# A change to a kernel

A Trainium2 kernel in raw Bass. Each change is traced through the code before it is run; then its result is given, and at the end why.

## The inputs

The reference program's inputs, by name, type and shape:

~~~text
x: float32 [8, 1024, 128]
adj: int32 [8, 1024, 1024]
L0_gnn_W: float32 [256, 128]
L0_gnn_b: float32 [128]
L1_gnn_Wqkv: float32 [384, 128]
L1_gnn_bqkv: float32 [384]
L1_gnn_Wo: float32 [128, 128]
L1_gnn_bo: float32 [128]
L1_gnn_ln1_g: float32 [128]
L1_gnn_ln1_b: float32 [128]
L1_gnn_W1: float32 [512, 128]
L1_gnn_b1: float32 [512]
L1_gnn_W2: float32 [128, 512]
L1_gnn_b2: float32 [128]
L1_gnn_ln2_g: float32 [128]
L1_gnn_ln2_b: float32 [128]
~~~

## The kernel

This version passes the check below. Parts that the changes do not touch are left out, as marked.

~~~python
import concourse.bass as bass
from concourse import mybir
from contextlib import ExitStack
fp32 = mybir.dt.float32
bf16 = mybir.dt.bfloat16
fp16 = mybir.dt.float16
i32 = mybir.dt.int32
fp8 = mybir.dt.float8e5
ALU = mybir.AluOpType
ACT = mybir.ActivationFunctionType
AX = mybir.AxisListType
B, N, C = 8, 1024, 128
P = 128
T = N // P
HALF = N // 2
TH = T // 2
S = 25
LW = 32
DEST, COUNT = 25, 26
HEADS, D = 8, 16
DFF = 4 * C
FC = DFF // P
EPS = 1e-5
SCALE = 1.0 / D ** 0.5
MASKED = -float(2 ** 100)
GROUP = 4
SPAN = P // GROUP
VW = D + 1
UNITS = 4
STEPS = UNITS * T
SAFE = 60.0 / SCALE
CHUNKS = 8
CW = N // CHUNKS
MAGIC = float(0x5F3759DF)
NA = 13
BASE = [16, 11, 10, 9, 8, 7, 6, 5]
CUTS = [[18, 20, S], [12, S], [11, S], [10, S], [9, S], [8, S], [7, S], [6, S]]
PACE = [(15, 3, 0, 21), (21, 3, 1, 24), (25, 3, 0, 28), (28, 3, 2, 31), (32, 3, 0, 34), (35, 3, 1, 37), (38, 3, 0, 39), (43, 3, 2, 45)]
PACE_1 = [(4, 3, 0, 8), (9, 3, 0, 10), (11, 3, 0, 12), (13, 3, 0, 14), (14, 3, 0, 15), (15, 3, 0, 16), (16, 3, 0, 16), (16, 3, 0, 16)]
PACE_2 = [(25, 3, 0, 31), (32, 3, 1, 35), (35, 3, 1, 38), (38, 3, 1, 41), (41, 3, 1, 43), (43, 3, 1, 45), (45, 3, 2, 47), (49, 3, 0, 50)]
PACE_3 = [(19, 4, 0, 24), (24, 4, 0, 26), (27, 4, 0, 29), (29, 3, 0, 31), (32, 3, 0, 34), (35, 3, 1, 37), (38, 3, 0, 39), (43, 3, 2, 45)]
EARLY_FIRSTS = 28
SCATTER_PACE = {2: 20, 3: 47}
SCATTER_LATE = 40
FIRST = 5
AHEAD = 2
SORT_BANK = (2, 1)
L0B, BO = range(2)
G2, B2R = range(2)
PROJECTIONS = [(0, 0), (1, 0), (1, 1), (0, 1)]
FAR_AT = {0: [(0, 0), (1, 1)], 1: [(2, 0)], 2: [(3, 1), (4, 0)], 4: [(5, 1)], 5: [(6, 2)], 6: [(7, 2)]}
FAR_AT_0 = {0: [(0, 0), (1, 1)], 1: [(2, 0)], 2: [(3, 1), (4, 0)], 4: [(5, 1)], 5: [(6, 0)], 6: [(7, 1)]}
NEAR_0 = [(0, 2), (1, 0), (2, 1), (3, 2), (4, 0), (5, 1), (6, 2), (7, 0)]
NEAR_AT = {17: [(0, 2)], 23: [(1, 2), (2, 0)], 24: [(3, 2), (4, 0)], 25: [(5, 2)], 31: [(6, 1), (7, 2)]}
NEAR_AT_1 = {17: [(0, 2), (1, 0)], 20: [(2, 2)], 21: [(3, 2)], 23: [(4, 2)], 24: [(5, 2)], 25: [(6, 2)], 31: [(7, 2)]}
H_AT = {17: (0, 2), 19: (2, 4), 21: (4, 5), 22: (5, 8)}
H_AT_1 = {22: (0, 4), 23: (4, 8)}
CTXT_AT, EARLY_CTXT_AT = [{3}, {3}], {20}
OUTPROJ_AT, EARLY_OUTPROJ_AT = [{4}, {5}], {21}
NT_AT, EARLY_NT_AT = [{8}, {8}], {25}
HID_AT = [{9: [(0, 0), (1, 1)], 10: [(2, 0), (3, 1)]}, {13: [(0, 1), (1, 2)], 14: [(2, 1), (3, 2)]}]
EARLY_HID_AT = {26: [(0, 1), (1, 2)], 27: [(2, 1), (3, 2)]}
FFN_AT = [{11: 0, 12: 1}, {15: 0, 16: 1}]
EARLY_FFN_AT = {28: 0, 29: 1}
SUM_AT, EARLY_SUM_AT = [{14}, {17}], {31}
PROJ_AT = {26: [(0, 0)], 27: [(1, 1)], 28: [(2, 2)], 29: [(3, 0)]}
PROJ_AT_1 = {28: [(0, 0), (1, 1)], 29: [(2, 2), (3, 0)]}
PROJ_BANK = dict(pair for pairs in PROJ_AT.values() for pair in pairs)
VALUE_BANK = (1, 2)
MASK_AT = {4: [(2, 2)], 7: [(2, 3)], 11: [(2, 4)], 12: [(2, 5)], 15: [(2, 6)], 16: [(2, 7)], 18: [(3, 0)], 21: [(3, 1)]}
MASK_AT_1 = {1: [(2, 0)], 2: [(2, 1)], 4: [(2, 2)], 6: [(2, 3)], 7: [(2, 4)], 11: [(2, 5)], 12: [(2, 6)], 15: [(2, 7)], 18: [(3, 0)], 21: [(3, 1)]}
MASK_AT_0 = {0: [(1, 6)], 1: [(1, 7)], 12: [(2, 0)], 13: [(2, 1)], 15: [(2, 2)], 17: [(2, 3)], 19: [(2, 4)], 20: [(2, 5)], 24: [(2, 6)], 25: [(2, 7)]}
MASK_AT_FRONT = {-2: {0: [(2, t) for t in range(T)]}, -1: {10: [(2, 0), (2, 1), (2, 2), (2, 3)], 24: [(2, 4), (2, 5)]}}
GRAPHS = 3
AGGS = 4
RANK_AT = {0: (-2, 3, 7, 8), 1: (0, 0, 2, 4), 2: (0, 19, 21, None), 3: (1, 11, 12, None)}
def rank_bank(r):
    return 1 if r == 2 else 2
def aggregate_steps(f):
    return {0: (5, 21, 25), 1: (22, 23, 27)}.get(f, (20, 21, 25))
def projections_at(f):
    return PROJ_AT_1 if f == 1 else PROJ_AT
def masks_at(s):
    return MASK_AT_FRONT.get(s, {}) if s < 0 else (MASK_AT_0, MASK_AT_1, MASK_AT)[min(s, 2)]
def near_at(f):
    return ({}, NEAR_AT_1)[f] if f < 2 else NEAR_AT
def rank_steps(r):
    return RANK_AT.get(r, (r - 2, 3, 7, None))
def base_of(f, t):
    return max(BASE[t], FIRST + 1) if f < AHEAD else BASE[t]
def cuts_of(f, t):
    return [c for c in CUTS[t] if c > base_of(f, t)]
def least(f):
    return FIRST if f < AHEAD else 0
def layer_done(p, h):
    return 4 * p + 2 * h + 1
def sum_turned(p, h):
    return 4 * p + 2 * h + 2
def layer_taken(p, h):
    return (2 * p + h) * (TH + 1) + 1
def sum_taken(p, h):
    return (2 * p + h + 1) * (TH + 1)
def tile_landings(f, t):
    return sum(base_of(e, t) for e in range(f + 1))
def firsts(f):
    return (T + 2) * min(f, AHEAD)
def lows(f):
    return firsts(AHEAD) + f - AHEAD + 1
class Chain:
    def __init__(self, eng, sem):
        self.eng, self.sem, self.n = eng, sem, 0
# ... lines 112 to 114 left out
    def settle(self):
        self.eng.wait_ge(self.sem, self.n)
# ... lines 117 to 119 left out
def program(nc, x, adj, L0_W, L0_b, Wqkv, bqkv, Wo, bo, ln1_g, ln1_b, W1, b1, W2, b2, ln2_g, ln2_b, out):
    h_rows = nc.dram_tensor("h_rows", [B * (N + 1), C], fp32).ap()
    lists = [nc.dram_tensor("neighbour_lists%d" % k, [N, LW], i32).ap() for k in range(2)]
    pooled = [nc.dram_tensor("pooled_rows%d" % k, [N, C], fp32).ap() for k in range(2)]
    ctx = ExitStack()
    with ctx:
        def sb(name, shape, dt=fp32):
            return ctx.enter_context(nc.sbuf_tensor(name, shape, dt))
        def sem(name):
            return ctx.enter_context(nc.semaphore(name))
# ... lines 130 to 132 left out
        before = sb("before", [P, P], bf16)
# ... lines 134 to 221 left out
        sc = ctx.enter_context(nc.psum_tensor("sc", [P, 4, HALF], fp32))
        cb = ctx.enter_context(nc.psum_tensor("cb", [P, HALF], fp32))
        m = ctx.enter_context(nc.psum_tensor("m", [P, 3, HALF], fp32))
# ... lines 225 to 274 left out
        s_largest = sem("largest")
# ... lines 276 to 307 left out
        ADJ = [s_adj_in0, s_adj_in1]
        VA = [s_va_in0, s_va_in1]
        VA_LOADS = 16 * (2 * GROUP - 1)
        W_LOADS = 16 * (1 + 3 + 1 + FC + 1 + 2 + 2 + 2 * 2 * GROUP + FC + 3 + 1)
        def live(g):
            return 0 <= g < B
        def rows_of(t):
            return t.rearrange("(t p) c -> p t c", p=P)
        def graph(t, g):
            return rows_of(t[g, :, :])
# ... lines 318 to 353 left out
        with nc.Block() as block:
            @block.sync
            def _(sp):
                def load_list_tile(l, t):
                    i = l * T + t
                    if i >= 2:
                        sp.wait_ge(s_adj_used, i - 1)
                    sp.dma_start(adj_t[:, t % 2, :], adj[l, t * P:(t + 1) * P, :]).then_inc(ADJ[t % 2], 16)
                def load_shift(g, qh):
                    sp.wait_ge(s_nflag, g + 1)
                    wide = sp.value_load(nflag_i[0:1, g % 2:g % 2 + 1], min_val=0, max_val=1)
                    with sp.If(wide > 0):
                        sp.wait_ge(s_gshift, 4 * g + 2 * qh + 2)
                        for h in range(HEADS):
                            q = queries_of(h // GROUP, g, qh)
                            at = h % GROUP * SPAN + (D - first_row(h) % SPAN)
                            sp.dma_start(q[at:at + 1, :], shf[h * TH:(h + 1) * TH, :]).then_inc(s_shift_in, 16)
                    with sp.Else():
                        sp.sem_inc(s_shift_in, 16 * HEADS)
                def turn_values(f, hg):
                    sp.wait_ge(s_v_sb, 2 * f + 2)
                    if f:
                        sp.wait_ge(s_pv, STEPS * f - (0 if hg else T))
                    for a in range(GROUP):
                        at = a * SPAN
                        h = hg * GROUP + a
                        sp.dma_start(va[0:P - at, hg, a, :, :], v_rows[at:P, h, :, :]).then_inc(VA[hg], 16)
                        if a:
                            sp.dma_start(va[P - at:P, hg, a, :, :], v_rows[0:at, h, :, :]).then_inc(VA[hg], 16)
# ... lines 383 to 385 left out
                def store_half(p, h):
                    sp.wait_ge(s_out_ready, 2 * p + h + 1)
                    k = slice(h * TH, (h + 1) * TH)
                    sp.dma_start(graph(out, p)[:, k, :], y2[:, k, :]).then_inc(s_out_stored, 16)
                def store_h_rows(l):
                    sp.wait_ge(s_h_ready, T * (l + 1))
                    if l == 0:
                        sp.wait_ge(s_h_rows_out, 16)
                    sp.dma_start(rows_of(table(l)), xh[:, :, :]).then_inc(s_h_rows_out, 16)
                def load_x1_half(f, h):
                    k = slice(h * TH, (h + 1) * TH)
                    sp.dma_start(x1[:, f % 2, k, :], graph(x, f)[:, k, :]).then_inc(s_x1_in, 16)
# ... lines 398 to 401 left out
                def load_h(f):
                    if f:
                        sp.wait_ge(s_hT_ready, 2 * f)
                    else:
                        sp.wait_ge(s_h_rows_out, 32)
                    sp.dma_start(hl[:, :, :], rows_of(table(f))).then_inc(s_hl_in, 16)
                def load_pooled(f):
                    sent(f + 1)
                    sp.wait_ge(s_aT_ready, 2 * f)
                    sp.dma_start(ag[:, :, :], rows_of(pooled[f % 2])).then_inc(s_ag_in, 16)
                def prologue():
                    load_x(0)
                    load_list_tile(0, 0)
                    load_list_tile(0, 1)
                    sp.wait_ge(s_setup, 1)
                    sp.dma_start(h_rows.rearrange("(b n) c -> b n c", b=B)[:, N, :], zero_rows).then_inc(s_h_rows_out, 16)
                    store_h_rows(0)
                    for t in range(2, T):
                        load_list_tile(0, t)
                    load_x(1)
                    load_h(0)
                    load_x1_half(0, 0)
                    load_x1_half(0, 1)
                    for t in range(4):
                        load_list_tile(1, t)
                    store_h_rows(1)
                    for t in range(4, T):
                        load_list_tile(1, t)
                    load_x(2)
                    load_list_tile(2, 0)
                    load_list_tile(2, 1)
                    turn_values(0, 0)
                def first_slot():
                    load_shift(0, 0)
                    turn_values(0, 1)
                    load_list_tile(2, 2)
                    load_list_tile(2, 3)
                    store_h_rows(2)
                    load_list_tile(2, 4)
                    load_h(1)
                    load_list_tile(2, 5)
                    load_x1_half(1, 0)
                    load_list_tile(2, 6)
                    load_x1_half(1, 1)
                    load_list_tile(2, 7)
                    load_x(3)
                    load_list_tile(3, 0)
                    load_list_tile(3, 1)
                    load_pooled(1)
                    load_shift(0, 1)
                    store_h_rows(3)
                    for t in range(2, 6):
                        load_list_tile(3, t)
                    turn_values(1, 0)
                prologue()
                first_slot()
                for s in range(1, B + 1):
                    g, p, f, r, l = s, s - 1, s + 1, s + 2, s + 3
                    if live(g):
                        load_shift(g, 0)
                        turn_values(g, 1)
                    if s == 1:
                        load_list_tile(3, 6)
                        load_list_tile(3, 7)
                    if live(l):
                        load_list_tile(l, 0)
                        load_list_tile(l, 1)
                        load_x(l)
                    if live(f):
                        load_h(f)
                    if live(l):
                        for t in range(2, 5):
                            load_list_tile(l, t)
                    if live(f):
                        load_pooled(f)
                    if live(l):
                        load_list_tile(l, 5)
                    store_half(p, 0)
                    if live(f):
                        load_x1_half(f, 0)
                    if live(g):
                        load_shift(g, 1)
                    store_half(p, 1)
                    if live(f):
                        load_x1_half(f, 1)
                    if live(l):
                        load_list_tile(l, 6)
                        store_h_rows(l)
                        load_list_tile(l, 7)
                    if live(g) and live(f):
                        turn_values(f, 0)
                sp.wait_ge(s_out_stored, 32 * B)
            def paced(f, t, k):
                pace = {1: PACE_1, 2: PACE_2, 3: PACE_3}.get(f, PACE)
                first, a_step, ahead, last = pace[t]
                return 2 * (STEPS * max(f - AHEAD, 0) + min(first + (k - least(f) + ahead) // a_step, last))
            def scatter_paced(r, t):
                if r in SCATTER_PACE:
                    return 2 * (SCATTER_PACE[r] + (t + 2) // 3)
                return 2 * (STEPS * (r - 1 - AHEAD) + SCATTER_LATE + (t + 1) // 3)
            def first_paced(t, k):
                return 2 * ((FIRST * t + k - EARLY_FIRSTS) // 3)
            @block.gpsimd
            def _(pool):
# ... lines 506 to 529 left out
                def load_lists(r):
                    pool.wait_ge(s_lists_out, 16 * T * (r + 1 - AHEAD))
                    k = r % 2
                    pool.dma_start(lsorted[:, k, :, :], rows_of(lists[k])).then_inc(s_lists_in, 16)
                def scatter_lists(r):
                    pool.wait_ge(s_ranks, 2 * (r + 1))
                    k = r % 2
                    for t in range(T):
                        pool.wait_ge(s_scores, scatter_paced(r, t))
                        pool.indirect_dma_start(out=lists[k][:, :], out_offset=bass.IndirectOffsetOnAxis(ap=rank_i[:, t:t + 1], axis=0),
                                                in_=lst[:, t, :], in_offset=None).then_inc(s_lists_out, 16)
                def send(f, t):
                    pool.wait_ge(s_pooled, f * T + t + 1)
                    k = f % 2
                    pool.indirect_dma_start(out=pooled[k][:, :], out_offset=bass.IndirectOffsetOnAxis(ap=lsorted[:, k, t, DEST:DEST + 1], axis=0),
                                            in_=agg[:, t % AGGS, :], in_offset=None).then_inc(s_pooled_out[t % AGGS], 16)
                def gather_tile(f, t):
                    i = f * T + t
# ... lines 548 to 570 left out
                def gather_first(f, t):
# ... lines 572 to 576 left out
                    for k in range(FIRST):
                        if f and first_paced(t, k) > 0:
                            pool.wait_ge(s_scores, first_paced(t, k))
                        pool.indirect_dma_start(out=first_slots(t)[:, k, :], out_offset=None, in_=h_rows[0:(f + 1) * (N + 1), :],
                                                in_offset=bass.IndirectOffsetOnAxis(ap=first_lst[:, t, k:k + 1], axis=0)).then_inc(s_pool[t], 16)
                def beta2(p):
                    k = p % 2
                    pool.wait_ge(s_h2_ready, 2 * p + 2)
                    nc.gpsimd.tensor_tensor(x1[:, k, :, :], x1[:, k, :, :], rows[:, B2R:B2R + 1, :].to_broadcast([P, T, C]), ALU.add).then_inc(s_x1b, 1)
                for f in range(B):
                    pool.wait_ge(s_h_rows_out, 16 * (f + 2))
                    if f < AHEAD:
                        for t in range(T):
                            gather_first(f, t)
                    else:
                        pool.wait_ge(s_lists_in, 16 * (f + 1 - AHEAD))
                    for t in range(T):
                        if f < AHEAD and t % TH == 0:
                            pool.wait_ge(s_lists_sorted, 2 * f + t // TH + 1)
                        gather_tile(f, t)
                        if f and t >= 2:
                            send(f, t - 2)
                        if t == T - 2 and f >= AHEAD:
                            if f + 1 < B:
                                scatter_lists(f + 1)
                            beta2(f - 1)
                    if f == 1:
                        send(f, T - 2)
                        send(f, T - 1)
                        scatter_lists(f + 1)
                        beta2(f - 1)
                    if f:
                        if f + 1 < B:
                            if f == 1:
                                pool.wait_ge(s_turned, T)
                            for k in range(AGGS) if f > 1 else ():
                                pool.wait_ge(s_pooled_out[k], 16 * T // AGGS * (f - 1))
                            load_lists(f + 1)
                        if f >= AHEAD:
                            send(f, T - 2)
                            send(f, T - 1)
                beta2(B - 1)
                for k in range(AGGS):
                    pool.wait_ge(s_pooled_out[k], 16 * T // AGGS * (B - 1))
            @block.vector
            def _(dve):
                ch = Chain(dve, s_chain)
                def moments(src, st, mv, tiles=(0, T)):
                    for t in range(*tiles):
                        ch.step(nc.vector.bn_stats(st[:, t, :], src(t)))
                    ch.settle()
# ... lines 628 to 630 left out
                def inverse_roots(mv, w, tiles=(0, T)):
                    k = slice(*tiles)
                    mv, w = mv[:, k, :], w[:, :, k]
                    v = mv[:, :, 1]
                    ch.step(nc.vector.tensor_scalar(w[:, 0, :], v, EPS, None, ALU.add))
                    ch.link(nc.vector.tensor_scalar(w[:, 1, :], v, EPS, 0.5, ALU.add, ALU.mult))
                    ch.link(nc.vector.tensor_scalar(w[:, 3, :].bitcast(i32), w[:, 0, :].bitcast(i32), 1, None,
                                                    ALU.logical_shift_right))
                    ch.link(nc.vector.tensor_scalar(w[:, 2, :].bitcast(i32), w[:, 3, :].bitcast(i32), -1.0, MAGIC,
# ... lines 640 to 672 left out
                def list_tile(l, t):
                    dve.wait_ge(ADJ[t % 2], 16 * (TH * l + t // 2 + 1))
                    if l:
                        dve.wait_ge(s_m1_ready, T * (l - 1) + t + 1)
                    nc.vector.scalar_tensor_tensor(out=keys[:, t, :], in0=adj_t[:, t % 2, :], scalar=0.0, in1=prio[:, :],
                                                   op0=ALU.not_equal, op1=ALU.mult).then_inc(s_adj_used, 1)
                    dve.wait_ge(s_adj_used, l * T + t + 1)
                    for c in range(CHUNKS):
                        ch.step(nc.vector.max(cand[:, t, 8 * c:8 * c + 8], keys[:, t, c * CW:(c + 1) * CW]))
                def merge_pair(t0):
                    pair = (t0, t0 + 1)
                    done = dict.fromkeys(pair, ch.n)
                    for k in range(4):
                        for t in pair:
                            dve.wait_ge(s_chain, done[t])
                            src = left[:, t % 2, :] if k else cand[:, t, :]
                            ch.step(nc.vector.max(vals[:, t, 8 * k:8 * k + 8], src))
                            done[t] = ch.n
                        if k < 3:
                            for t in pair:
                                dve.wait_ge(s_chain, done[t])
                                src = left[:, t % 2, :] if k else cand[:, t, :]
                                ch.step(nc.vector.match_replace(out=left[:, t % 2, :], in_to_replace=vals[:, t, 8 * k:8 * k + 8], in_values=src, imm_value=0.0))
                                done[t] = ch.n
                    ch.settle()
                def find_crowded():
                    ch.settle()
                    eighth = cand[:, :, :].rearrange("p t (c k) -> p t c k", k=8)[:, :, :, 7]
                    ch.link(nc.vector.tensor_reduce(full[:, 1:1 + T], eighth, AX.X, ALU.max))
                    nc.vector.tensor_reduce(full[:, 0:1], full[:, 1:1 + T], AX.X, ALU.max).then_inc(s_full_ready, 1)
                def crowded_tiles(r):
                    dve.wait_ge(s_full_rows, r + 1)
                    ch.link(nc.vector.tensor_reduce(crowded[:, :], m[0:1, rank_bank(r), 0:P], AX.X, ALU.max))
                    ch.link(nc.vector.tensor_copy(crowded_i[:, :], crowded[:, :]))
                    again = dve.value_load(crowded_i[0:1, 0:1], min_val=0, max_val=N)
                    with dve.If(again > 0):
                        if r:
                            dve.wait_ge(s_v_ready, 2 * max(r - 1, 1))
                        if r > 3:
                            dve.wait_ge(s_out_stored, 32 * (r - 3))
                        for t in range(T):
                            for k in range(4):
                                key = left_keys if k else keys[:, t, :]
                                v = vals[:, t, 8 * k:8 * k + 8]
                                at = 8 * T * r + 8 * t + 2 * k
                                nc.vector.max(v, key).then_inc(s_crowded, 1)
                                dve.wait_ge(s_crowded, at + 1)
                                nc.vector.match_replace(out=left_keys, in_to_replace=v, in_values=key, imm_value=0.0).then_inc(s_crowded, 1)
                                dve.wait_ge(s_crowded, at + 2)
                    with dve.Else():
                        dve.sem_inc(s_crowded, 8 * T)
                def make_lists(r):
                    ch.link(nc.vector.tensor_scalar(rprod[:, :, 0:S], vals[:, :, 0:S], 0.0, None, ALU.is_gt))
                    ch.link(nc.vector.tensor_reduce(cnt[:, :], rprod[:, :, 0:S], AX.X, ALU.add))
                    levels = level[:, :].rearrange("p (a v) -> p a v", a=1).to_broadcast([P, T, COUNT])
                    counts = cnt[:, :].rearrange("p (t a) -> p t a", a=1).to_broadcast([P, T, COUNT])
                    ch.step(nc.vector.tensor_tensor(above[:, :, :], counts, levels, ALU.is_gt))
                    ch.link(nc.vector.tensor_tensor(onehot[:, :, :], counts, levels, ALU.is_equal))
                    ch.link(nc.vector.tensor_reduce(rprod[:, 0, :], above[:, :, :].rearrange("p t v -> p v t"), AX.X, ALU.add))
                    nc.vector.tensor_copy(abovesum[:, :], rprod[:, 0, :]).then_inc(s_rank_in, 1)
                    node = node_i[:, :].rearrange("p (t a) -> p t a", a=1)
                    count = cnt[:, :].rearrange("p (t a) -> p t a", a=1)
                    if r < AHEAD:
                        ch.step(nc.vector.tensor_scalar(list_rows[:, :, 0:S], vals[:, :, 0:S], -1.0, float(N), ALU.mult, ALU.add))
                        ch.step(nc.vector.tensor_copy(list_rows[:, :, DEST:DEST + 1], node))
                        nc.vector.tensor_copy(list_rows[:, :, COUNT:COUNT + 1], count).then_inc(s_ranks, 1)
                        return
                    if r > AHEAD:
                        dve.wait_ge(s_lists_out, 16 * T * (r - AHEAD))
                    ch.step(nc.vector.tensor_scalar(lst[:, :, 0:S], vals[:, :, 0:S], -1.0, float(N + r * (N + 1)), ALU.mult, ALU.add))
                    ch.step(nc.vector.tensor_copy(lst[:, :, DEST:DEST + 1], node))
                    nc.vector.tensor_copy(lst[:, :, COUNT:COUNT + 1], count).then_inc(s_ranks, 1)
                def list_ranks(r):
                    dve.wait_ge(s_rank_counts, r + 1)
                    dve.wait_ge(s_ranks, 2 * r + 1)
                    ch.settle()
                    ch.link(nc.vector.tensor_tensor(rprod[:, :, :], m[:, rank_bank(r), 0:T * COUNT].rearrange("p (t v) -> p t v", t=T), onehot[:, :, :], ALU.mult))
                    ch.link(nc.vector.tensor_reduce(cnt[:, :], rprod[:, :, :], AX.X, ALU.add))
                    if r >= AHEAD:
                        nc.vector.tensor_copy(rank_i[:, :], cnt[:, :]).then_inc(s_ranks, 1)
                        return
                    nc.vector.tensor_scalar(cnt[:, :], cnt[:, :], -1.0, float(N), ALU.mult, ALU.add).then_inc(s_ranks, 1)
                    dve.wait_ge(s_ranks, 2 * r + 2)
                    dve.wait_ge(s_m1_ready, T * (r + 1))
                    for t in range(T):
                        last = nc.vector.tensor_scalar(keys[:, t, :], prio[:, :], cnt[:, t:t + 1], None, ALU.is_equal)
                    last.then_inc(s_rank_rows, 1)
# ... lines 760 to 793 left out
                def landed(f, t):
# ... lines 795 to 799 left out
                    dve.wait_ge(s_pool[t], 16 * tile_landings(f, t))
                def low_levels(f):
                    landed(f, 0)
                    nc.vector.tensor_reduce(agg[:, 0, :], nba[:, f * T % 2, :, :].rearrange("p k c -> p c k"), AX.X, ALU.max).then_inc(s_first_pooled, 1)
                def pool_tile(f, t):
                    i = f * T + t
                    a = agg[:, t % AGGS, :]
                    if t == 0 and f < AHEAD:
                        dve.wait_ge(s_lists_sorted, 2 * f + 2)
                    elif t == 0:
                        dve.wait_ge(s_lists_in, 16 * (f + 1 - AHEAD))
                    n = dve.value_load(lsorted[0:1, f % 2, t, COUNT:COUNT + 1], min_val=0, max_val=S)
                    if t == 0 and f >= AHEAD:
                        dve.wait_ge(s_first_pooled, lows(f))
                    else:
                        landed(f, t)
                    def fold(v):
                        ch.link(nc.vector.tensor_reduce(aggx[:, :], v.rearrange("p k c -> p c k"), AX.X, ALU.max))
                        ch.link(nc.vector.tensor_tensor(a, a, aggx[:, :], ALU.max))
                    def further(level):
                        lo, hi = base_of(f, t), cuts_of(f, t)[level]
                        at = ch.n
                        if level + 1 < len(cuts_of(f, t)):
                            with dve.If(n > hi):
                                further(level + 1)
                            many, ch.n = ch.n - at, at
                            with dve.Else():
                                dve.wait_ge(s_more[f][t], 16 * (hi - lo))
                                for v in slots_of(t, i, lo, hi):
                                    fold(v)
                                if many > ch.n - at:
                                    dve.sem_inc(s_chain, many - (ch.n - at))
                            ch.n = at + many
                        else:
                            dve.wait_ge(s_more[f][t], 16 * (hi - lo))
                            for v in slots_of(t, i, lo, hi):
                                fold(v)
                    first, *rest = slots_of(t, i, least(f), base_of(f, t))
                    if t or f < AHEAD:
                        ch.link(nc.vector.tensor_reduce(a, first.rearrange("p k c -> p c k"), AX.X, ALU.max))
                    for v in rest:
                        fold(v)
                    at = ch.n
                    with dve.If(n > base_of(f, t)):
                        further(0)
                    with dve.Else():
                        dve.sem_inc(s_chain, ch.n - at)
                    ch.settle()
                    dve.sem_inc(s_pooled, 1)
                def context(g, u):
                    qh, hg = divmod(u, 2)
                    dve.wait_ge(s_ctx_rows, UNITS * g + u + 1)
                    c = m[:, 2, :].rearrange("p (t g d) -> p t g d", t=TH, g=GROUP)
                    ch.link(nc.vector.reciprocal(rden[:, :, :], c[:, :, :, D]))
                    rd = rden[:, :, :].rearrange("p t (g a) -> p t g a", a=1).to_broadcast([P, TH, GROUP, D])
                    o = ctxn[:, qh * TH:(qh + 1) * TH, hg * GROUP * D:(hg + 1) * GROUP * D].rearrange("p t (g d) -> p t g d", d=D)
                    nc.vector.tensor_tensor(o, c[:, :, :, 0:D], rd, ALU.mult).then_inc(s_ctxn, 1)
                def residual(p, halves):
                    for h in halves:
                        dve.wait_ge(s_proj_ready, 2 * p + h + 1)
                        k = slice(h * TH, (h + 1) * TH)
                        nc.vector.scalar_tensor_tensor(out=y[:, k, :], in0=h2[:, p % 2, k, :], scalar=0.0,
                                                       in1=m[:, h, :].rearrange("p (t c) -> p t c", t=TH), op0=ALU.max, op1=ALU.add).then_inc(s_y_ready, 1)
                    tiles = (halves[0] * TH, (halves[-1] + 1) * TH)
                    dve.wait_ge(s_y_ready, 2 * p + halves[-1] + 1)
                    moments(lambda t: y[:, t, :], st3, mv3, tiles)
                    ch.link(inverse_roots(mv3, nw3, tiles))
                    for t in range(*tiles):
                        nc.vector.tensor_scalar(y[:, t, :], y[:, t, :], nw3[:, 4, t:t + 1], nw3[:, 3, t:t + 1], ALU.mult, ALU.add).then_inc(s_n_ready, 1)
                def add_input(p, h):
                    dve.wait_ge(s_ffn_ready, layer_done(p, h))
                    half = turned[:, h * HALF:(h + 1) * HALF]
                    nc.vector.scalar_tensor_tensor(out=half, in0=m[:, h, :], scalar=b2c[:, 0:1], in1=half, op0=ALU.add, op1=ALU.add).then_inc(s_ffn_used, 1)
                def finish(p, h):
                    tiles = (h * TH, (h + 1) * TH)
                    k = slice(*tiles)
                    def ffn(t):
                        return m[:, h, t % TH * C:(t % TH + 1) * C]
                    dve.wait_ge(s_ffn_ready, sum_turned(p, h))
                    moments(ffn, st4, mv4, tiles)
                    ch.link(inverse_roots(mv4, nw4, tiles))
                    dve.wait_ge(s_qk_ready, 4 * min(p + 2, B))
                    if p:
                        dve.wait_ge(s_out_stored, 32 * p)
                    for t in range(*tiles):
                        nc.vector.tensor_scalar(y2[:, t, :], ffn(t), nw4[:, 4, t:t + 1], nw4[:, 3, t:t + 1], ALU.mult, ALU.add).then_inc(s_ffn_used, 1)
                    dve.wait_ge(s_ffn_used, sum_taken(p, h))
                    ch.link(nc.vector.tensor_tensor(y2[:, k, :], y2[:, k, :], rows[:, G2:G2 + 1, :].to_broadcast([P, TH, C]), ALU.mult))
                    dve.wait_ge(s_x1b, p + 1)
                    nc.vector.tensor_tensor(y2[:, k, :], y2[:, k, :], x1[:, p % 2, k, :], ALU.add).then_inc(s_out_ready, 1)
                def first_norm(l):
                    dve.wait_ge(s_x_in, 16 * (l + 1))
                    moments(lambda t: xh[:, t, :], st1, mv1)
                    inverse_roots(mv1, nw1).then_inc(s_rstd1, 1)
                def linear(f):
                    dve.wait_ge(s_x1_in, 32 * (f + 1))
                    for h in range(2):
                        dve.wait_ge(s_lin_ready, 2 * f + h + 1)
                        v = x1[:, f % 2, h * TH:(h + 1) * TH, :]
                        nc.vector.scalar_tensor_tensor(out=v, in0=m[:, h, :].rearrange("p (t c) -> p t c", t=TH), scalar=0.0, in1=v,
                                                       op0=ALU.max, op1=ALU.add).then_inc(s_lin_used, 1)
                    dve.wait_ge(s_lin_used, 2 * f + 2)
                    moments(lambda t: x1[:, f % 2, t, :], st2, mv2)
                    ch.link(inverse_roots(mv2, nw2))
                    for h in range(2):
                        for t in range(h * TH, (h + 1) * TH):
                            last = nc.vector.tensor_scalar(h2[:, f % 2, t, :], x1[:, f % 2, t, :], nw2[:, 4, t:t + 1], nw2[:, 3, t:t + 1], ALU.mult, ALU.add)
                        last.then_inc(s_h2_ready, 1)
                def largest(f, j):
                    a, h = PROJECTIONS[j]
                    dve.wait_ge(s_qk_sb, 8 * f + 2 * j + 2)
                    nc.vector.tensor_reduce(amax[:, a, h:h + 1], m[:, PROJ_BANK[j], :], AX.X, ALU.max, apply_absolute_value=True).then_inc(s_largest, 1)
                def products(f):
                    dve.wait_ge(s_largest, 4 * f + 4)
                    ch.link(nc.vector.tensor_reduce(pmax[:, :], amax[:, :, :], AX.X, ALU.max))
                    ch.link(nc.vector.tensor_tensor(pmax[:, :], pmax[:, :], bqk_abs[:, :, 0], ALU.add))
                    nc.vector.tensor_tensor(prod[:, :], pmax[:, 0:1], pmax[:, 1:2], ALU.mult).then_inc(s_prod_ready, 1)
                def flag(f):
                    dve.wait_ge(s_flag_row, f + 1)
                    ch.link(nc.vector.tensor_reduce(nflag[0:1, :], m[0:1, 0, 0:HEADS], AX.X, ALU.max))
                    nc.vector.tensor_scalar(nflag_i[0:1, f % 2:f % 2 + 1], nflag[0:1, :], SAFE, None, ALU.is_gt).then_inc(s_nflag, 1)
                def wide_maxima(g, qh):
                    dve.wait_ge(s_nflag, g + 1)
                    wide = dve.value_load(nflag_i[0:1, g % 2:g % 2 + 1], min_val=0, max_val=1)
                    count = HEADS * TH
                    at = (2 * g + qh) * count
                    with dve.If(wide > 0):
                        for tq in range(TH):
                            for hg in range(2):
                                last = nc.vector.tensor_copy(q_tile[:, hg, :], queries_of(hg, g, qh)[:, tq * P:(tq + 1) * P])
                            last.then_inc(s_gmax, 1)
                            for h in range(HEADS):
                                k = h * TH + tq
                                dve.wait_ge(s_gscores, at + HEADS * tq + h + 1)
                                nc.vector.tensor_reduce(shift[:, k:k + 1], sc[:, 2 * (h % 2):2 * (h % 2) + 2, :].rearrange("p a n -> p (a n)"),
                                                        AX.X, ALU.max).then_inc(s_gmax, 1)
                        dve.wait_ge(s_gmax, (2 * g + qh + 1) * (count + TH))
                        nc.vector.tensor_scalar(shift[:, :], shift[:, :], -1.0, None, ALU.mult).then_inc(s_gshift, 1)
                        dve.wait_ge(s_gshift_row, 2 * g + qh + 1)
                        nc.vector.tensor_copy(shf[:, :], sc[0:count, 0, 0:P]).then_inc(s_gshift, 1)
                    with dve.Else():
                        dve.sem_inc(s_gscores, count)
                        dve.sem_inc(s_gshift_row, 1)
                        dve.sem_inc(s_gmax, count + TH)
                        dve.sem_inc(s_gshift, 2)
# ... lines 945 to 1007 left out
                def first_slot():
# ... lines 1009 to 1052 left out
                    list_tile(3, 2)
                    largest(1, 2)
                    largest(1, 3)
                    products(1)
                    flag(1)
                    list_tile(3, 3)
                    merge_pair(2)
                def second_slot():
                    wide_maxima(1, 0)
                    low_levels(2)
                    pool_tile(2, 0)
                    list_tile(3, 4)
                    context(0, 3)
                    list_tile(3, 5)
                    pool_tile(2, 1)
                    merge_pair(4)
                    residual(0, (0, 1))
                    list_tile(3, 6)
                    pool_tile(2, 2)
                    list_tile(3, 7)
                    find_crowded()
                    merge_pair(6)
                    pool_tile(2, 3)
                    context(1, 0)
                    crowded_tiles(3)
                    make_lists(3)
                    pool_tile(2, 4)
                    list_ranks(3)
                    list_tile(4, 0)
                    add_input(0, 0)
                    first_norm(4)
                    finish(0, 0)
                    pool_tile(2, 5)
                    list_tile(4, 1)
                    merge_pair(0)
                    wide_maxima(1, 1)
                    pool_tile(2, 6)
                    add_input(0, 1)
                    list_tile(4, 2)
                    finish(0, 1)
                    context(1, 1)
                    pool_tile(2, 7)
                    list_tile(4, 3)
                    merge_pair(2)
                def middle(s):
                    g, p, f, r, l = s, s - 1, s + 1, s + 2, s + 3
                    if live(g):
                        wide_maxima(g, 0)
                    if live(f):
                        pool_tile(f, 3)
                    if live(p):
                        context(p, 3)
                    if live(r):
                        find_crowded()
                        crowded_tiles(r)
                        make_lists(r)
                    if live(f):
                        pool_tile(f, 4)
                    if live(p):
                        residual(p, (1,) if s == B else (0, 1))
                    if live(f):
                        pool_tile(f, 5)
                    if live(r):
                        list_ranks(r)
                    if live(l):
                        list_tile(l, 0)
                    if live(f):
                        pool_tile(f, 6)
                    if live(g):
                        context(g, 0)
                    if live(l):
                        first_norm(l)
                        list_tile(l, 1)
                        merge_pair(0)
                    if live(p) and s < B:
                        add_input(p, 0)
                    if live(l):
                        list_tile(l, 2)
                    if live(f):
                        pool_tile(f, 7)
                    if live(p) and s < B:
                        finish(p, 0)
                    if live(l):
                        list_tile(l, 3)
                    if live(g):
                        wide_maxima(g, 1)
                    if live(p):
                        add_input(p, 1)
                    if live(l):
                        merge_pair(2)
                    if live(p):
                        finish(p, 1)
                    if live(g):
                        context(g, 1)
                setup()
                prologue()
                first_slot()
                for s in range(1, B + 1):
                    g, p, f, r, l = s, s - 1, s + 1, s + 2, s + 3
                    if s == 1:
                        second_slot()
                    else:
                        middle(s)
                    if s == B - 1:
                        residual(g, (0,))
                    if live(l):
                        list_tile(l, 4)
                    if live(r) and s > 1:
                        low_levels(r)
                    if live(f):
                        linear(f)
                    if live(r) and s == 1:
                        low_levels(r)
                    if live(r):
                        pool_tile(r, 0)
                        pool_tile(r, 1)
                    if live(g):
                        context(g, 2)
                    if s == B - 1:
                        add_input(g, 0)
                        finish(g, 0)
                    if live(f):
                        largest(f, 0)
                    if live(l):
                        list_tile(l, 5)
                    if live(f):
                        largest(f, 1)
                    if live(l):
                        merge_pair(4)
                    if live(f):
                        largest(f, 2)
                    if live(l):
                        list_tile(l, 6)
# ... lines 1186 to 1195 left out
            def _(act):
# ... lines 1197 to 1258 left out
                def mask_tile(f, t):
                    act.wait_ge(s_adj_used, T * f + t + 1)
                    nc.scalar.activation(m1[:, f % GRAPHS, t, :], keys[:, t, :], ACT.Copy, saturate=False).then_inc(s_m1_ready, 1)
                def first_norm(l, t):
                    if t == 0:
                        act.wait_ge(s_rstd1, l + 1)
                    nc.scalar.activation(xh[:, t, :], xh[:, t, :], ACT.Relu, bias=nw1[:, 3, t:t + 1], scale=nw1[:, 4, t:t + 1]).then_inc(s_h_ready, 1)
# ... lines 1266 to 1289 left out
                for s in range(-3, B + 1):
                    g, p, f, r, l = s, s - 1, s + 1, s + 2, s + 3
                    for n in range(STEPS):
# ... lines 1293 to 1298 left out
                        if live(g):
                            for kt, bank in (FAR_AT if g else FAR_AT_0).get(n, ()):
                                bar(g, kt, bank, 1, s_far_counts, s_far_ready)
                        for e, h, _ in closing(s, n, CTXT_AT, EARLY_CTXT_AT):
# ... lines 1303 to 1305 left out
                        for e, h, at in closing(s, n, HID_AT, EARLY_HID_AT):
                            for k, bank in at[n]:
                                hidden(e, h * FC + k, bank)
                        for ahead, t in masks_at(s).get(n, ()):
                            if live(s + ahead):
                                mask_tile(s + ahead, t)
                        if s == -2 and n == 10:
                            for kt, bank in NEAR_0:
                                bar(0, kt, bank, 0, s_near_counts, s_near_ready)
                        if s == 0 and n in (7, 8):
                            for t in range((n - 7) * TH, (n - 6) * TH):
                                first_norm(2, t)
                        if live(l) and l not in (0, 2):
                            for t in range(*(H_AT if l > 4 else H_AT_1).get(n, (0, 0))):
                                first_norm(l, t)
                        if live(f):
                            if n in (18, 19) if f else n in (3, 4):
                                h = n - (18 if f else 3)
                                half_out(hT[:, h * HALF:(h + 1) * HALF], 0, s_hT_ready, 2 * f + h + 1, s_hT_sb)
                            for kt, bank in near_at(f).get(n, ()):
                                bar(f, kt, bank, 0, s_near_counts, s_near_ready)
                            if n == aggregate_steps(f)[0]:
                                halves_out(aT, f, s_aT_ready, s_aT_sb)
# ... lines 1329 to 1332 left out
                            if n == 30:
                                value_rows(f, 0)
                                value_rows(f, 1)
                            for j, bank in projections_at(f).get(n, ()):
                                projection(f, j, bank)
            @block.tensor
            def _(pe):
                freed = [None, None, None]
                def refill(bank):
                    if freed[bank]:
# ... lines 1343 to 1510 left out
                def turn_sum(p, h):
# ... lines 1512 to 1515 left out
                    freed[h] = (s_ffn_used, sum_taken(p, h))
                def linear(f, h):
                    refill(h)
                    bias_rows(h, L0B)
                    pe.wait_ge(s_hT_sb, 2 * f + h + 1)
                    pe.wait_ge(s_aT_sb, 2 * f + h + 1)
                    if f == 0:
                        pe.wait_ge(s_first_pooled, T + 1 + h)
                    for t in range(TH):
                        cols = slice((h * TH + t) * P, (h * TH + t + 1) * P)
                        o = m[:, h, t * C:(t + 1) * C]
                        nc.tensor.matmul(o, hT[:, cols], w_l0[:, 0, :], start=False, stop=False)
                        last = nc.tensor.matmul(o, aT[:, cols], w_l0[:, 1, :], start=False, stop=(t == TH - 1))
                    last.then_inc(s_lin_ready, 1)
                    freed[h] = (s_lin_used, 2 * f + h + 1)
# ... lines 1531 to 1646 left out
_INS = ['x', 'adj', 'L0_gnn_W', 'L0_gnn_b', 'L1_gnn_Wqkv', 'L1_gnn_bqkv', 'L1_gnn_Wo', 'L1_gnn_bo', 'L1_gnn_ln1_g', 'L1_gnn_ln1_b',
        'L1_gnn_W1', 'L1_gnn_b1', 'L1_gnn_W2', 'L1_gnn_b2', 'L1_gnn_ln2_g', 'L1_gnn_ln2_b']
_OUTS = [((B, N, C), 'float32')]
def kernel(**inputs):
# ... lines 1651 to 1656 left out
    for name in _INS:
        a = _np.ascontiguousarray(inputs[name])
        arrays[f"in_{name}_dram"] = a
        args.append(nc.dram_tensor(f"in_{name}_dram", a.shape, _mybir.dt.from_np(a.dtype), kind="ExternalInput").ap())
    for i, (shape, dtype) in enumerate(_OUTS):
        dt = _mybir.dt.from_np(_np.dtype(dtype))
        args.append(nc.dram_tensor(f"out_{i}_dram", shape, dt, kind="ExternalOutput").ap())
# ... lines 1664 to 1667 left out
~~~

## The check

Each version is built for the chip and then run in the instruction-level simulator with its race detector on. The run must end, and the outputs must be finite and agree with the reference within bounds. A version can fail by a data race, a semaphore race, a deadlock, NaN or inf, wrong values, a read of memory that it has not written, or a refusal by the build. The simulator fills memory that was never written with NaN and refuses most reads of bytes that still belong to an earlier tile.

## Change 1, to the kernel above

~~~diff
--- before.py
+++ after.py
@@ -37,8 +37,8 @@
 CUTS = [[18, 20, S], [12, S], [11, S], [10, S], [9, S], [8, S], [7, S], [6, S]]
 PACE = [(15, 3, 0, 21), (21, 3, 1, 24), (25, 3, 0, 28), (28, 3, 2, 31), (32, 3, 0, 34), (35, 3, 1, 37), (38, 3, 0, 39), (43, 3, 2, 45)]
 PACE_1 = [(4, 3, 0, 8), (9, 3, 0, 10), (11, 3, 0, 12), (13, 3, 0, 14), (14, 3, 0, 15), (15, 3, 0, 16), (16, 3, 0, 16), (16, 3, 0, 16)]
-PACE_2 = [(25, 3, 0, 31), (32, 3, 1, 35), (35, 3, 1, 38), (38, 3, 1, 41), (41, 3, 1, 43), (43, 3, 1, 45), (45, 3, 2, 47), (49, 3, 0, 50)]
-PACE_3 = [(19, 4, 0, 24), (24, 4, 0, 26), (27, 4, 0, 29), (29, 3, 0, 31), (32, 3, 0, 34), (35, 3, 1, 37), (38, 3, 0, 39), (43, 3, 2, 45)]
+PACE_2 = [(25, 3, 0, 31), (32, 3, 1, 35), (35, 3, 1, 38), (38, 3, 1, 41), (41, 3, 1, 43), (42, 3, 0, 44), (44, 3, 0, 46), (46, 3, 0, 48)]
+PACE_3 = [(18, 4, 0, 23), (23, 3, 0, 26), (26, 3, 0, 29), (29, 3, 0, 31), (32, 3, 0, 34), (35, 3, 1, 37), (38, 3, 0, 39), (43, 3, 2, 45)]
 EARLY_FIRSTS = 28
 SCATTER_PACE = {2: 20, 3: 47}
 SCATTER_LATE = 40
@@ -55,6 +55,7 @@
 NEAR_AT_1 = {17: [(0, 2), (1, 0)], 20: [(2, 2)], 21: [(3, 2)], 23: [(4, 2)], 24: [(5, 2)], 25: [(6, 2)], 31: [(7, 2)]}
 H_AT = {17: (0, 2), 19: (2, 4), 21: (4, 5), 22: (5, 8)}
 H_AT_1 = {22: (0, 4), 23: (4, 8)}
+H_AT_3 = {24: (0, 4), 25: (4, 8)}
 CTXT_AT, EARLY_CTXT_AT = [{3}, {3}], {20}
 OUTPROJ_AT, EARLY_OUTPROJ_AT = [{4}, {5}], {21}
 NT_AT, EARLY_NT_AT = [{8}, {8}], {25}
@@ -73,7 +74,7 @@
 MASK_AT_FRONT = {-2: {0: [(2, t) for t in range(T)]}, -1: {10: [(2, 0), (2, 1), (2, 2), (2, 3)], 24: [(2, 4), (2, 5)]}}
 GRAPHS = 3
 AGGS = 4
-RANK_AT = {0: (-2, 3, 7, 8), 1: (0, 0, 2, 4), 2: (0, 19, 21, None), 3: (1, 11, 12, None)}
+RANK_AT = {0: (-2, 3, 7, 8), 1: (0, 0, 2, 4), 2: (0, 21, 22, None), 3: (1, 11, 12, None)}
 def rank_bank(r):
     return 1 if r == 2 else 2
 def aggregate_steps(f):
@@ -450,9 +451,10 @@
                     load_pooled(1)
                     load_shift(0, 1)
                     store_h_rows(3)
-                    for t in range(2, 6):
+                    for t in range(2, 5):
                         load_list_tile(3, t)
                     turn_values(1, 0)
+                    load_list_tile(3, 5)
                 prologue()
                 first_slot()
                 for s in range(1, B + 1):
@@ -596,7 +598,7 @@
                         gather_tile(f, t)
                         if f and t >= 2:
                             send(f, t - 2)
-                        if t == T - 2 and f >= AHEAD:
+                        if t == T - 2 and f > AHEAD:
                             if f + 1 < B:
                                 scatter_lists(f + 1)
                             beta2(f - 1)
@@ -605,6 +607,9 @@
                         send(f, T - 1)
                         scatter_lists(f + 1)
                         beta2(f - 1)
+                    if f == AHEAD:
+                        scatter_lists(f + 1)
+                        send(f, T - 2)
                     if f:
                         if f + 1 < B:
                             if f == 1:
@@ -612,9 +617,12 @@
                             for k in range(AGGS) if f > 1 else ():
                                 pool.wait_ge(s_pooled_out[k], 16 * T // AGGS * (f - 1))
                             load_lists(f + 1)
+                        if f > AHEAD:
+                            send(f, T - 2)
                         if f >= AHEAD:
-                            send(f, T - 2)
                             send(f, T - 1)
+                        if f == AHEAD:
+                            beta2(f - 1)
                 beta2(B - 1)
                 for k in range(AGGS):
                     pool.wait_ge(s_pooled_out[k], 16 * T // AGGS * (B - 1))
@@ -1072,35 +1080,56 @@
                     list_tile(3, 7)
                     find_crowded()
                     merge_pair(6)
+                    context(1, 0)
                     pool_tile(2, 3)
-                    context(1, 0)
                     crowded_tiles(3)
                     make_lists(3)
                     pool_tile(2, 4)
                     list_ranks(3)
+                    add_input(0, 0)
+                    pool_tile(2, 5)
                     list_tile(4, 0)
-                    add_input(0, 0)
-                    first_norm(4)
                     finish(0, 0)
-                    pool_tile(2, 5)
-                    list_tile(4, 1)
-                    merge_pair(0)
                     wide_maxima(1, 1)
+                    add_input(0, 1)
                     pool_tile(2, 6)
-                    add_input(0, 1)
-                    list_tile(4, 2)
+                    pool_tile(2, 7)
                     finish(0, 1)
                     context(1, 1)
-                    pool_tile(2, 7)
+                    list_tile(4, 1)
+                    first_norm(4)
+                    merge_pair(0)
+                def second_slot_end():
+                    linear(2)
+                    list_tile(4, 2)
                     list_tile(4, 3)
+                    context(1, 2)
+                    largest(2, 0)
                     merge_pair(2)
+                    largest(2, 1)
+                    low_levels(3)
+                    largest(2, 2)
+                    pool_tile(3, 0)
+                    largest(2, 3)
+                    products(2)
+                    flag(2)
+                    list_tile(4, 4)
+                    pool_tile(3, 1)
+                    list_tile(4, 5)
+                    merge_pair(4)
+                    pool_tile(3, 2)
+                    list_tile(4, 6)
+                    list_tile(4, 7)
+                    merge_pair(6)
                 def middle(s):
                     g, p, f, r, l = s, s - 1, s + 1, s + 2, s + 3
                     if live(g):
                         wide_maxima(g, 0)
+                    if s == 2:
+                        context(p, 3)
                     if live(f):
                         pool_tile(f, 3)
-                    if live(p):
+                    if live(p) and s != 2:
                         context(p, 3)
                     if live(r):
                         find_crowded()
@@ -1151,18 +1180,18 @@
                     g, p, f, r, l = s, s - 1, s + 1, s + 2, s + 3
                     if s == 1:
                         second_slot()
+                        second_slot_end()
+                        continue
                     else:
                         middle(s)
                     if s == B - 1:
                         residual(g, (0,))
                     if live(l):
                         list_tile(l, 4)
-                    if live(r) and s > 1:
+                    if live(r):
                         low_levels(r)
                     if live(f):
                         linear(f)
-                    if live(r) and s == 1:
-                        low_levels(r)
                     if live(r):
                         pool_tile(r, 0)
                         pool_tile(r, 1)
@@ -1316,7 +1345,7 @@
                             for t in range((n - 7) * TH, (n - 6) * TH):
                                 first_norm(2, t)
                         if live(l) and l not in (0, 2):
-                            for t in range(*(H_AT if l > 4 else H_AT_1).get(n, (0, 0))):
+                            for t in range(*(H_AT if l > 4 else H_AT_3 if l == 3 else H_AT_1).get(n, (0, 0))):
                                 first_norm(l, t)
                         if live(f):
                             if n in (18, 19) if f else n in (3, 4):
~~~

### Trace

1. Hunks in order.
   - `PACE_2` and `PACE_3`: the `s_scores` thresholds for gathers of graphs 2 and 3.
   - `H_AT_3`: the steps at which ACT's `first_norm(3)` runs, now 24 and 25.
   - `RANK_AT[2]`: PE steps 19, 21 become 21, 22; the bank is `rank_bank(2)` = 1.
   - SP `first_slot`: `load_list_tile(3, 5)` moves behind `turn_values(1, 0)`; it touches `adj_t[:, 1]`, `ADJ[1]` and `s_adj_used`.
   - Pool, f = 2: `scatter_lists(3)` moves from t = 6 to after the tile loop, `send(2, 6)` goes ahead of `load_lists(3)`, and `beta2(1)` goes last.
   - DVE `second_slot`: `context(1, 0)`, `pool_tile(2, 5..7)`, `list_tile(4, 0..1)`, `first_norm(4)` and the `add_input`/`finish` calls are reordered; `list_tile(4, 2)` and `(4, 3)` leave it.
   - DVE `second_slot_end`: new, replaces the common tail for s = 1.
   - `middle(2)`: `context(1, 3)` goes ahead of `pool_tile(3, 3)`.
   - The main DVE loop drops the s = 1 special case of `low_levels(r)` in its tail. ACT selects `H_AT_3` when l == 3.

2. Paces. For f = 2, `paced` gives 2·min(first + …, last). Tile 7 now ends at 48, so the largest wait is `s_scores` ≥ 96, which is slot 1 after 16 steps. Can DVE's earlier `pool_tile(2, 7)` block PE before that? It stands after `add_input(0, 1)`, whose matmuls are at `FFN_AT` 15 and 16, and before `finish(0, 1)`, whose `turn_sum` is at `SUM_AT` 17. Nothing printed makes PE's first 16 steps need `finish(0, 1)`. No cycle shows here.

3. `RANK_AT[2]` at 21 and 22. Step 22 is also `aggregate_steps(1)[1]`'s neighbour: (22, 23, 27). The code that uses the steps on PE is left out, as are `count_edges` and `rank_counts`, so the order in bank 1 is not visible. Not decided.

4. SP `first_slot`. `load_list_tile(3, 5)` has i = 29 and waits `s_adj_used` ≥ 28, met by `list_tile(3, 3)` at the end of DVE's first slot. Ahead of it, `turn_values(1, 0)` waits `s_v_sb` ≥ 4 and `s_pv` ≥ 32 − 8 = 24, both work of slot 0. DVE's `list_tile(3, 5)` is in the second slot, behind `context(0, 3)`. Closed by that position.

5. Pool, f = 2. `scatter_lists(3)` waits `s_ranks` ≥ 8, the second increment of `list_ranks(3)`, which DVE runs before `pool_tile(2, 5)`. Its pace is at most 2·(47 + 3) = 100, slot 1 after 18 steps. `send(2, 6)` waits `s_pooled` ≥ 23. Then `s_pooled_out[k]` ≥ 32; could `send(2, 6)` on semaphore 2 meet this for graph 1? The agg-slot waits are in `landed`, partly left out, so this cannot be closed in full. `load_lists(3)` needs `s_lists_out` ≥ 256, two scatters of 8 tiles: consistent. `beta2(1)` is late, but `finish(1, 0)` waits `s_x1b` ≥ 2 and comes in slot 2.

6. `second_slot`, list tiles. `list_tile(4, 0)` waits `s_m1_ready` ≥ 25 and `ADJ[0]`; ACT masks (3, 0) at step 1. `list_tile(4, 1)` waits 26, step 2. ACT's `mask_tile(4, 1)` at step 21 of slot 1 waits `s_adj_used` ≥ 34, so it now waits for DVE past `context(1, 1)`. Unit 1 ends at step 15, but the step at which its rows are made is left out. No cycle follows from printed lines there.

7. `second_slot_end` begins with `linear(2)` and only then runs `list_tile(4, 2)`. What must have happened on SP for `linear(2)` to finish? It waits `s_lin_ready` ≥ 5. PE's `linear(2, 0)` waits `s_aT_sb` ≥ 2·2 + 0 + 1 = 5. The aggregated rows of graph 2 reach the chip by `load_pooled(2)`, which does `sp.dma_start(ag[:, :, :], rows_of(pooled[f % 2])).then_inc(s_ag_in, 16)`. The transposes from `ag` to `aT` are in left-out lines, but `ag` is filled for graph 2 only by this call.

8. SP's order at s = 1, with g = 1, f = 2, l = 4, which the diff does not touch:
   - `load_shift(1, 0)`, `turn_values(1, 1)`, list tiles (3, 6) and (3, 7);
   - (4, 0): i = 32, waits 31; (4, 1): i = 33, waits 32; `load_x(4)`; `load_h(2)`;
   - `for t in range(2, 5): load_list_tile(l, t)`: (4, 2) waits 33, (4, 3) waits 34, (4, 4) has i = 36 and waits `s_adj_used` ≥ 35;
   - only then `load_pooled(f)`.

   SP executes its waits in program order, so `load_pooled(2)` is not issued until `s_adj_used` reaches 35.

9. Who raises `s_adj_used` to 35? The printed increment is in `list_tile`, one per tile. Graphs 0 to 3 give 32. The new `second_slot` runs `list_tile(4, 0)` and `list_tile(4, 1)`, giving 34. The 35th comes from `list_tile(4, 2)`, which DVE reaches only after `linear(2)`.
   - DVE: `linear(2)` waits for PE's `s_lin_ready`.
   - PE: waits for `s_aT_sb`, which needs `ag` of graph 2.
   - SP: `load_pooled(2)` stands behind `load_list_tile(4, 4)`, which waits for 35.
   - 35 needs DVE past `linear(2)`.

   The cycle is closed.

10. Can the cycle be broken elsewhere? In the version before, `second_slot` held `list_tile(4, 2)` and `(4, 3)`, and the common tail ran `list_tile(l, 4)`, all before `linear(f)`, so 35 was reached first. `middle(s)` still runs (l, 0) to (l, 3) and the tail runs (l, 4) before `linear`, so only s = 1 is hurt. For graph 0 the aggregated rows come another way (`if f == 0: pe.wait_ge(s_first_pooled, …)`), but f = 2 has no such branch in `linear`. An old `ag` does not serve either: `s_aT_sb` must advance to 5, beyond graph 1's 3 and 4, and `load_pooled(1)` supplied only graph 1.

11. Remaining places, briefly.
   - In the tail, `largest(2, j)` and `flag(2)` wait on projections that follow `linear(2)`.
   - `low_levels(3)` and `pool_tile(3, 0..2)` need `load_lists(3)`, which Pool issues after `send(2, 6)`.
   - `continue` skips the common tail, whose calls `second_slot_end` lists again; the end of that tail is left out.
   - `middle(2)` moving `context(1, 3)` earlier only takes an earlier wait on `s_ctx_rows` 8.

   None of these comes before the block in step 9.

12. Weighing. The SP/DVE/PE cycle in slot 1 is certain on every schedule: the wait is for 35, the count stops at 34, and every queue involved holds its program order. No race or wrong value found comes earlier. The one link taken from left-out code is that `aT` of graph 2 is transposed from `ag`; the printed `s_ag_in` increment and the printed `s_aT_ready` and `s_aT_sb` waits agree with it. Forecast: the run stops with DVE in `linear(2)` and SP in `load_list_tile(4, 4)`.

Verdict before the run: it deadlocks (chance of passing: 5 in 100).

### Result

The version deadlocked.

~~~text
DeadlockException: Deadlock detected!
simulate(): machine quiescent with 7 timeline(s) still parked — deadlock:
  Core 0: SP waits for DVE, DVE waits for SP.
  The program has branches, so an instruction said to be still to come may never run.
  Core 0: SP is stuck at I-265 (DMACopy, kernel.py:362): adj_used (Sem114) is 34 and must be >= 35. DVE I-12607 (TensorScalarPtr, kernel.py:685) would add 1, but comes 43 instructions after I-12546, where DVE is stuck; 29 more instructions would add to it.
  Core 0: DVE is stuck at I-12546 (EventSemaphore, just before kernel.py:907): x1_in (Sem207) is 64 and must be >= 96. SP I-276 (DMACopy, kernel.py:398) would add 16, but comes 6 instructions after I-265, where SP is stuck; 11 more instructions would add to it.
  Core 0: PE is stuck at I-24052 (EventSemaphore, just before kernel.py:1378): ag_in (Sem206) is 16 and must be >= 32. SP I-271 (DMACopy, kernel.py:412) would add 16, but comes 3 instructions after I-265, where SP is stuck; 5 more instructions would add to it.
  Core 0: ACT is stuck at I-19244 (Activation, kernel.py:1266): aT_ready (Sem210) is 4 and must be >= 5. PE I-24056 (Matmult, kernel.py:1378) would add 1, but comes 4 instructions after I-24052, where PE is stuck; 11 more instructions would add to it.
  Core 0: PL is stuck at I-3811 (EventSemaphore, just before kernel.py:564): scores (Sem236) is 106 and must be >= 108. PE I-24075 (Matmult, kernel.py:1466) would add 1, but comes 21 instructions after I-24052, where PE is stuck; 405 more instructions would add to it.
~~~

## Trying a fix

Step 9 found this: SP I-265 is `load_list_tile(4, 4)`, `adj_used` 34 against 35; DVE waits in `linear(2)` for `x1_in` 96, PE for `ag_in` 32. `load_list_tile(4, 5)` needs 36, also before `load_x1_half(2, 0)`; thus both uses must precede `linear(2)`, leaving SP's order alone.

~~~diff
--- before.py
+++ after.py
@@ -1101,7 +1101,7 @@
                     merge_pair(0)
                 def second_slot_end():
-                    linear(2)
                     list_tile(4, 2)
                     list_tile(4, 3)
+                    linear(2)
                     context(1, 2)
                     largest(2, 0)
~~~

Tiles (4, 2) and (4, 3) are loaded at counts 33 and 34, and their masks of graph 3 precede the block, so the count reaches 36. SP can then issue `load_pooled(2)` and both `x1` halves. The later loads wait for 37 and 38, met after `flag(2)` and `pool_tile(3, 1)` without a printed cycle. The remaining risk is a race or a wait in left-out lines that the deadlock hid, such as Pool's new order. Chance of passing: 83 in 100.

The patched version passed the check.

The try credits step 9 with too much: the waits for `x1_in` 96 and `ag_in` 32 come from the messages, while step 9 named `s_lin_ready` and `s_aT_sb`. The run confirms that the cycle is gone and that Pool's new order and the later tail hid no second fault in the simulator; the patched version was not run on a chip. The patch cures the fault. It gives up `linear(2)` running ahead of `list_tile(4, 2)` and `(4, 3)`. SP's loads of (4, 4) and (4, 5) could instead move behind `load_x1_half(2, 1)`, which would keep that order.

## Why change 1 failed

The rule is from the code: each engine's waits run in program order, so an increment behind a wait cannot feed what that wait needs. In the kernel before, `second_slot` ran (4, 2) and (4, 3) ahead of `linear`, which protected SP's loads. The Trainium skill's page on debugging hangs lists unsatisfiable semaphore waits as a cause, so a chip would hang too (not run).

The trace in hindsight. The forecast was right. Steps 8 and 9 decided it.

Step 9, "`linear(2)` waits for PE's `s_lin_ready`", names the wrong wait for DVE. It is parked at the earlier `s_x1_in` ≥ 96, short of `load_x1_half`, which step 8 never reached. So "SP/DVE/PE cycle" in step 12 is really SP and DVE alone, on printed lines; PE is held too, at `ag_in`, 16 of 32.

The guess on `ag` feeding `aT` was not needed, though PE's wait agrees. Pool's wait at 108 exceeds graph 2's 96 and 100, so Pool had passed the waits of step 5. That does not show which sends met `s_pooled_out`, the doubt of step 5; the patched version, whose Pool code is the same, settles it for the check. Step 5 also miscounts in "the second increment of `list_ranks(3)`": `make_lists(3)` makes graph 3's first increment of `s_ranks`, and `list_ranks(3)` makes only the second. Step 3 rested on left-out lines; the patched version settles it for the check.

To carry over. When work on one engine moves behind a call, list every wait of that call, its first included, and check whether a queue that feeds it, directly or through other engines, holds an earlier wait for the moved work's increments.
